# A change to a kernel

A Trainium2 kernel in raw Bass for eight cores. Each change is traced through the code before it is run; then its result is given, and at the end why.

## The inputs

From the reference program:

~~~python
kernel_name = 'mk_flamingo_gated_d1_seqx_r2_7ab65c'
~~~

The reference program's inputs, by name, type and shape, before any split over the cores:

~~~text
x: float32 [4, 1024, 512]
ctx_1024: float32 [4, 2048, 512]
mask_BxS2_ik0: int32 [4, 2048]
g_xattn: float32 [1]
g_ffn: float32 [1]
L0_xattn_Wq: float32 [512, 512]
L0_xattn_bq: float32 [512]
L0_xattn_Wk: float32 [512, 512]
L0_xattn_bk: float32 [512]
L0_xattn_Wv: float32 [512, 512]
L0_xattn_bv: float32 [512]
L0_ffn_m1: float32 [512, 64]
L0_ffn_m2: float32 [64, 32, 64]
L0_ffn_mb: float32 [32, 64]
L0_ffn_w1: float32 [512, 32, 64]
L0_ffn_w2: float32 [64, 32, 512]
L0_ffn_b2: float32 [512]
~~~

## The kernel

This version passes the check below. Parts that the changes do not touch are left out, as marked.

~~~python
from contextlib import ExitStack
import concourse.bass as bass
from concourse import mybir
F32 = mybir.dt.float32
F16 = mybir.dt.float16
I32 = mybir.dt.int32
ACT = mybir.ActivationFunctionType
ALU = mybir.AluOpType
AX_X = mybir.AxisListType.X
P = 128
B, SQ, SKV, D, H = 4, 1024, 2048, 512, 16
CORES = 8
W = D // H
SCALE = float(W) ** -0.5
# ... lines 15 to 17 left out
DFF = D1 * D2
DL = 64
KT = D // P
FT = DFF // P
N = 512
BANKS = 8
HG = P // W
GROUPS = H // HG
CC = SKV // N
JT = SKV // P
ST = N // P
HALF = KT // 2
LN_STEPS = 10
HI0, HI1, LO, MASK_ROW, ONE_ROW, ROWS = 0, W, 2 * W, 3 * W, 3 * W + 1, 3 * W + 2
# ... lines 32 to 42 left out
for _g in range(2, GROUPS):
    _next = [item for c in range(CC) for item in chunk_items(_g, c)]
    LATER += _next[:LEAD] + [("turn", _g - 1)] + _next[LEAD:]
LATER += [("turn", GROUPS - 1)]
def norm_statistics(dve, n, moments, stats, small, step):
    base = LN_STEPS * n
    var_eps, root, inv, tmp, rstd = (small[:, k, :] for k in range(5))
    total, gap, mean = (moments[:, k, :] for k in range(3))
    dve.wait_ge(step, base + 1)
    dve.tensor_tensor(total, stats[:, :, 1], stats[:, :, 4], ALU.add)
    dve.tensor_tensor(gap, stats[:, :, 1], stats[:, :, 4], ALU.subtract)
    dve.tensor_tensor(tmp, stats[:, :, 2], stats[:, :, 5], ALU.add).then_inc(step, 1)
    dve.wait_ge(step, base + 2)
    dve.tensor_scalar(mean, total, 0.5, None, ALU.mult)
    dve.tensor_tensor(inv, gap, gap, ALU.mult)
    dve.tensor_scalar(rstd, tmp, 1.0 / D, EPS, ALU.mult, ALU.add).then_inc(step, 1)
    dve.wait_ge(step, base + 3)
    dve.scalar_tensor_tensor(var_eps, inv, 0.25, rstd, ALU.mult, ALU.add).then_inc(step, 1)
def norm_scale(dve, n, small, sqrt_done, step):
# ... lines 62 to 70 left out
    dve.tensor_scalar(tmp, rstd, -0.5, 1.5, ALU.mult, ALU.add).then_inc(step, 1)
    dve.wait_ge(step, base + 8)
    dve.tensor_tensor(rstd, inv, tmp, ALU.mult).then_inc(step, 1)
def norm_root(act, n, small, sqrt_done, step):
    act.wait_ge(step, LN_STEPS * n + 4)
    act.activation(small[:, 1, :], small[:, 0, :], ACT.Sqrt).then_inc(sqrt_done, 1)
def pair_product(pe, out, left, right, tiles=range(KT), start=True, stop=True):
# ... lines 78 to 83 left out
def project(nc, ident, banks, x, ctxT, mask, WqT, WkT, WvT, bq, bk, stacks, V, maxima, neg_max, shift, shift_loaded, w1, w2,
            w_spilled, spill_stored, g_attn, g_ffn, gate):
    K, Q = stacks
# ... lines 87 to 89 left out
    load_of = {name: n for n, name in enumerate(LOADS)}
    SPLITS = ["k", "c0", "v", "q", "c1", "c2", "c3"]
    split_of = {name: n for n, name in enumerate(SPLITS)}
    PAIR = {"c0": 0, "x": 1, "c1": 0, "c2": 1, "c3": 0}
    STEPS = [("K", 0, m) for m in range(GROUPS)] + [("T", 0, k) for k in range(KT)]
    STEPS += [("V", 0, s) for s in range(ST)] + [("Q", 0, m) for m in range(GROUPS)]
    for kind, c in (("K", 1), ("V", 1), ("K", 2), ("K", 3), ("V", 2), ("V", 3)):
        STEPS += [(kind, c, at) for at in range(ST)]
    assert GROUPS == ST and CC == 4
    def number(kind, c, at):
        return STEPS.index((kind, c, at))
    SPILL_RING = 4
    SPILL_COLS = DFF // 2
    SPILLS = 2 * KT * DFF // SPILL_COLS
    SPILL_F = SPILL_COLS // D
    C3_AT = number("V", 1, ST - 1)
    SPILL_STEPS = [n for n in range(number("K", 1, 1), len(STEPS)) if n not in (C3_AT, C3_AT + 1)][:SPILLS]
# ... lines 107 to 110 left out
    for n, (kind, c, at) in enumerate(STEPS):
# ... lines 112 to 115 left out
    two_step = [n for n, step in enumerate(STEPS) if step[0] != "V"]
    LOS = {n: i for i, n in enumerate(two_step)}
    with ExitStack() as ctx:
        def sb(name, shape, dt):
            return ctx.enter_context(nc.sbuf_tensor(name, shape, dt))
        def sem(name):
            return ctx.enter_context(nc.semaphore(name))
        stage = sb("stage", [P, STAGES, KT, N], F32)
        w_pair = {n: sb(f"w{n}_pair", [P, 2, KT, D], F16) for n in "kvq"}
        w_h, w_l = ({n: w_pair[n][:, i] for n in "kvq"} for i in range(2))
        pair_h = sb("pair_h", [P, 2, KT, N], F16)
        pair_l = sb("pair_l", [P, 2, KT, N], F16)
        out_h = sb("out_h", [P, 2, GROUPS, N], F16)
        out_l = sb("out_l", [P, 2, GROUPS, N], F16)
        bq_f = sb("bq_f", [P, KT], F32)
        bq_s = sb("bq_s", [P, KT], F32)
        bk_f = sb("bk_f", [P, KT], F32)
        mask_i = sb("mask_i", [H * CC, N], I32)
        mask_h = sb("mask_h", [H * CC, N], F16)
        ones_h = sb("ones_h", [H * CC, N], F16)
# ... lines 136 to 179 left out
        def out_buffer(kind, c):
            turn = ["K0", "Q0", "K1", "K2", "K3"].index(f"{kind}{c}")
            before = [None, None, keys_stored[0], queries_stored, keys_stored[1]][turn]
            return turn % 2, before
        with nc.Block() as block:
            @block.sync
            def _(sp):
# ... lines 187 to 200 left out
                def store(out, kind, c, half, sems):
                    buf, _ = out_buffer(kind, c)
                    groups = slice(half * GROUPS // 2, (half + 1) * GROUPS // 2)
                    sp.wait_ge(lo_done, LOS[number(kind, c, groups.stop - 1)] + 1)
                    first, second, third = (out_h, out_h, out_l) if kind == "K" else (out_h, out_l, out_h)
                    for at, src in ((HI0, first), (HI1, second), (LO, third)):
                        for h in range(HG):
                            to = out[at:at + W, groups, h, c * N:(c + 1) * N]
                            sp.dma_start(to, src[h * W:(h + 1) * W, buf, groups]).then_inc(sems[half], 16)
# ... lines 210 to 216 left out
                for n, g in enumerate((g_attn, g_ffn)):
                    sp.dma_start(gate[:, 0, n:n + 1], g.partition_broadcast(P)).then_inc(gates_loaded, 16)
# ... lines 219 to 223 left out
                sp.dma_start(K[ONE_ROW:ONE_ROW + 1].rearrange("o g h t -> o (g h t)"), ones_h[:]).then_inc(rows_stored, 16)
                sp.dma_start(Q[MASK_ROW:MASK_ROW + 1].rearrange("o g h t -> o (g h t)"), ones_h[0:H, :]).then_inc(rows_stored, 16)
                sp.wait_ge(mask_ready, 1)
                sp.dma_start(K[MASK_ROW:MASK_ROW + 1].rearrange("o g h t -> o (g h t)"), mask_h[:]).then_inc(rows_stored, 16)
                store(K, "K", 0, 0, keys_stored[0])
                sp.wait_ge(bank_filled, number("T", 0, KT - 1) + 1)
# ... lines 230 to 232 left out
                store(K, "K", 0, 1, keys_stored[0])
                sp.wait_ge(split_lo["q"], 2)
                load("c3")
                for half in range(2):
                    store(Q, "Q", 0, half, queries_stored)
                for c in range(1, CC):
                    for half in range(2):
                        store(K, "K", c, half, keys_stored[c])
                sp.wait_ge(slot_free, OPEN.index(("turn", 0)) + 1)
                sp.dma_start(Q[ONE_ROW:ONE_ROW + 1, 0].rearrange("o h t -> o (h t)"), shift[:, 0, :]).then_inc(shift_loaded, 16)
# ... lines 243 to 248 left out
            def _(pool):
                pool.memset(ident[:], 0.0).then_inc(ident_zero, 1)
                pool.wait_ge(ident_zero, 1)
                pool.affine_select(out=ident[:], in_=ident[:], compare_op=ALU.not_equal, fill=1.0, base=0,
# ... lines 253 to 255 left out
                def split_lo_of(name):
                    for half in range(2):
                        pool.wait_ge(split_hi, hi_number(name, half) + 1)
                        pool.tensor_tensor(part(split_to(name, pair_l, w_l), half), part(source(name), half),
                                           part(split_to(name, pair_h, w_h), half), ALU.subtract
# ... lines 261 to 269 left out
                def spill_split(n):
                    pool.wait_ge(spill_hi, n + 1)
                    pool.tensor_tensor(part(w_l["q"], n % 2), spill_place(n), part(w_h["q"], n % 2), ALU.subtract
# ... lines 273 to 277 left out
                for i, name in enumerate(("c1", "c2")):
# ... lines 279 to 287 left out
            def _(act):
                def split(name, halves=range(2)):
                    if name == "c1":
                        act.wait_ge(bank_filled, number("V", 0, ST - 1) + 1)
                    elif name == "c2":
                        act.wait_ge(bank_filled, number("Q", 0, GROUPS - 1) + 1)
                    elif name == "c3":
                        act.wait_ge(bank_filled, number("V", 1, ST - 1) + 1)
                    for half in halves:
# ... lines 297 to 300 left out
                        act.activation(part(split_to(name, pair_h, w_h), half), part(source(name), half), ACT.Copy
                                       ).then_inc(split_hi, 1)
                def leave(n):
# ... lines 304 to 311 left out
                    if kind == "V":
                        act.activation(V[:, c * ST + at, :], bank, ACT.Copy).then_inc(values_out, 1)
                        return
                    if kind == "K":
                        ins = act.activation(out_h[:, out_buffer(kind, c)[0], at, :], bank, ACT.Identity, bias=bk_f[:, at:at + 1])
                    elif kind == "Q":
                        ins = act.activation(out_h[:, out_buffer(kind, c)[0], at, :], bank, ACT.Identity, bias=bq_s[:, at:at + 1])
                    else:
                        ins = act.activation(pair_h[:, PAIR["x"], at, :], bank, ACT.Copy)
                    ins.then_inc(hi_done, 1)
                def spill_hi_of(n):
# ... lines 323 to 325 left out
                    act.activation(part(w_h["q"], n % 2), spill_place(n), ACT.Copy).then_inc(spill_hi, 1)
# ... lines 327 to 335 left out
                for n, (kind, c, at) in enumerate(STEPS):
                    leave(n)
                    if (kind, c, at) == ("K", 0, 0):
                        split("v")
                    if (kind, c, at) == ("V", 0, 1):
                        split("q")
                    if (kind, c, at) == ("V", 0, ST - 1):
                        split("c1")
                    if (kind, at) == ("Q", GROUPS - 1):
                        split("c2")
                    if (kind, c, at) == ("V", 1, ST - 1):
                        split("c3")
                    if n in SPILL_STEPS:
                        piece = SPILL_STEPS.index(n)
# ... lines 350 to 352 left out
                    if n == SPILL_STEPS[-1] + 1:
                        spill_store(SPILLS - 1)
                        act.wait_ge(gates_loaded, 16 * 2)
                        act.activation(gate[:, 1, :], gate[:, 0, :], ACT.Tanh)
# ... lines 357 to 359 left out
            def _(dve):
                def weight_lo(name, halves=range(2)):
                    for half in halves:
                        dve.wait_ge(split_hi, hi_number(name, half) + 1)
                        dve.tensor_tensor(part(split_to(name, pair_l, w_l), half), part(source(name), half),
                                          part(split_to(name, pair_h, w_h), half), ALU.subtract).then_inc(split_lo[name], 1)
                def leave(n):
                    kind, c, at = STEPS[n]
                    bank = banks[:, n % RING, :]
                    if kind == "V":
# ... lines 370 to 376 left out
                    if kind == "T":
                        ins = dve.tensor_tensor(pair_l[:, PAIR["x"], at, :], bank, pair_h[:, PAIR["x"], at, :], ALU.subtract)
                    else:
                        buf = out_buffer(kind, c)[0]
                        bias = bk_f if kind == "K" else bq_s
                        ins = dve.scalar_tensor_tensor(out_l[:, buf, at, :], bank, bias[:, at:at + 1], out_h[:, buf, at, :],
                                                       ALU.add, ALU.subtract)
# ... lines 384 to 398 left out
                def norm_rows():
                    rows = source("x")
                    for s in range(ST):
                        wait_loaded(dve, "x", s // HALF)
                        last = dve.bn_stats(stats[:, s, :], rows[:, s, :])
# ... lines 404 to 407 left out
                    for s in range(ST):
                        last = dve.tensor_scalar(rows[:, s, :], rows[:, s, :], moments[:, 2, s:s + 1], small[:, 4, s:s + 1],
                                                 ALU.subtract, ALU.mult)
# ... lines 411 to 415 left out
                dve.tensor_scalar(mask_h[:], mask_i[:], MASKED, -MASKED, ALU.mult, ALU.add).then_inc(mask_ready, 1)
                dve.tensor_scalar(bq_s[:], bq_f[:], SCALE, None, ALU.mult).then_inc(mask_ready, 1)
                norm_rows()
                for n, (kind, c, at) in enumerate(STEPS):
                    if (kind, c, at) == ("V", 0, 1):
# ... lines 421 to 425 left out
                    for i, item in enumerate(items_in[n]):
# ... lines 427 to 433 left out
            def _(pe):
# ... lines 435 to 438 left out
                def leaving(n):
                    if STEPS[n][0] == "V":
                        pe.wait_ge(values_out, sum(step[0] == "V" for step in STEPS[:n + 1]))
                    else:
                        pe.wait_ge(lo_done, LOS[n] + 1)
                def step(n):
# ... lines 445 to 449 left out
                    if kind == "Q" and at == 0:
                        pe.wait_ge(lo_done, LOS[number("T", 0, KT - 1)] + 1)
                        pe.wait_ge(split_lo["q"], 2)
                    elif kind == "V" and (c, at) == (0, 0):
# ... lines 454 to 457 left out
                    if kind == "T":
                        for s in range(ST):
                            last = pe.transpose(bank[:, s * P:(s + 1) * P], source("x")[:, s, cols], ident[:])
                        last.then_inc(bank_filled, 1)
                        return
                    left, right = {"K": (weight("k", cols), moving(f"c{c}")), "Q": (weight("q", cols), moving("x")),
                                   "V": (moving(f"c{c}", cols), weight("v", slice(0, D)))}[kind]
                    items = items_in[n]
                    for k in range(KT):
                        if kind == "K" and at == 0 and k % HALF == 0:
                            pe.wait_ge(split_lo[f"c{c}"], k // HALF + 1)
                        last = pair_product(pe, bank, left, right, [k], start=(k == 0), stop=(k == KT - 1))
                        if k == KT - 1:
                            last.then_inc(bank_filled, 1)
                        for i in items[len(items) * k // KT:len(items) * (k + 1) // KT]:
                            slot(i)
                def first_keys():
                    groups = [slice(m * P, (m + 1) * P) for m in range(GROUPS)]
                    def products(w, pair, half, start=False):
                        for m, cols in enumerate(groups):
# ... lines 478 to 488 left out
                    for m, cols in enumerate(groups):
                        pair_product(pe, banks[:, m, :], weight("k", cols), moving("c0"), range(HALF, KT), start=False
                                     ).then_inc(bank_filled, 1)
                def slot(n):
# ... lines 493 to 496 left out
                    if kind == "turn":
                        pe.wait_ge(neg_max_ready, 1)
                        pe.transpose(bank[:, 0:P], neg_max[:], ident[:]).then_inc(slot_filled, 1)
# ... lines 500 to 505 left out
                        pe.wait_ge(keys_stored[c][0], 16 * STACK_DMAS)
                    pe.matmul(bank, Q[0:ONE_ROW, g, h, s * P:(s + 1) * P], K[0:ONE_ROW, g, h, c * N:(c + 1) * N],
                              start=True, stop=True).then_inc(slot_filled, 1)
                first_keys()
# ... lines 510 to 516 stand in the diff
    QUADS = UNITS // 2
    QUADS_OF = PAIRS // 2
    SCORES = 2 * HG
    SCORE_RING, SLOT_RING, SUM_BANK, O_BANK, DEN_BANK = 3, 2, 5, 6, 7
    SLOT_BANK = SCORE_RING
    LAST_RING = SCORE_RING + 1
    LAST_SCORE = SCORES * PAIRS * (GROUPS - 1)
    assert LAST_SCORE % SCORE_RING == 0
    SPREAD = PAIRS * (GROUPS - 1) - 1
    EVEN = len(LATER) - 1
    items_of = [list(range(EVEN * u // SPREAD, EVEN * (u + 1) // SPREAD)) if u < SPREAD else [] for u in range(UNITS)]
# ... lines 528 to 534 stand in the diff
        return 3 * quad - (quad == QUADS)
    def pool_heads(g):
        return HG - 1 if g < GROUPS - 1 else HG // 2
    def sum_banks(g):
        return banks[:, SUM_BANK + 1 - (HG - pool_heads(g)):SUM_BANK + 1, :]
    with ExitStack() as ctx:
        def sb(name, shape, dt):
            return ctx.enter_context(nc.sbuf_tensor(name, shape, dt))
        def sem(name):
            return ctx.enter_context(nc.semaphore(name))
        probs = sb("probs", [P, 2, 2, HG, N], F32)
# ... lines 546 to 551 stand in the diff
        bv_loaded = sem("bv_loaded")
        bv_scaled = sem("bv_scaled")
        slot_filled = sem("slot_filled")
        slot_free = sem("slot_free")
        neg_max_ready = sem("neg_max_ready")
        scores_ready = sem("scores_ready")
        exp_done = sem("exp_done")
        pv_done = sem("pv_done")
        pool_summed = sem("pool_summed")
# ... lines 561 to 565 left out
        def slot_of(entry):
            return LATER.index(entry)
        with nc.Block() as block:
            @block.sync
            def _(sp):
                def load_shift(g):
                    sp.wait_ge(slot_free, slot_of(("turn", g)) + 1)
                    sp.dma_start(Q[ONE_ROW:ONE_ROW + 1, g].rearrange("o h t -> o (h t)"), shift[:, g, :]).then_inc(shift_loaded, 16)
                def load_weight(to, part, w, groups_done):
                    if groups_done > 0:
                        sp.wait_ge(exp_done, SCORES * PAIRS * groups_done)
                    pieces, _, _, cols = w_spilled.shape
                    sp.dma_start(to.rearrange("p k (m c) -> p (k m) c", c=cols),
                                 w_spilled[w * pieces // 2:(w + 1) * pieces // 2, :, part, :].rearrange("n p c -> p n c")
# ... lines 580 to 589 stand in the diff
                load_shift(2)
                load_weight(w2_h, 0, 1, 2)
# ... lines 592 to 600 stand in the diff
                    total, own = quad_sum[:, quad % 2], pool_heads(quad // QUADS_OF)
                    if quad >= 2:
                        pool.wait_ge(den_done, quad - 1)
                    pool.wait_ge(exp_done, SCORES * (2 * quad + 1))
                    pool.tensor_tensor(total[:, 0:own], probs[:, 0, 0, 0:own], probs[:, 0, 1, 0:own], ALU.add
                                       ).then_inc(pool_summed, 1)
                    pool.wait_ge(exp_done, SCORES * (2 * quad + 1) + HG)
# ... lines 608 to 627 stand in the diff
                    act.wait_ge(pv_done, 2 * PAIRS * (g + 1))
                    act.activation(heads[:, g, :], banks[:, O_BANK, :], ACT.Copy).then_inc(o_copied, 1)
                for u in range(UNITS):
                    quad = u // 2
                    for q in range(SCORES):
                        jj, h = divmod(q, HG)
                        if h == 0 and u >= 2:
                            act.wait_ge(pv_done, 2 * (u - 2) + jj + 1)
                            act.wait_ge(pool_summed, 3 * (quad - 1) + (2 + jj if u % 2 else 1))
                            act.wait_ge(dve_summed, 2 * (u - 2) + jj + 1)
                        act.wait_ge(scores_ready, SCORES * u + q + 1)
                        act.activation(probs[:, u % 2, jj, h, :], banks[:, score_bank(SCORES * u + q), :], ACT.Exp
# ... lines 640 to 645 stand in the diff
            @block.vector
            def _(dve):
                def slot(n):
                    kind, g = LATER[n][:2]
# ... lines 650 to 661 left out
                def add(u, jj):
                    g, p = divmod(u, PAIRS)
                    total, terms = sum_banks(g), probs[:, u % 2, jj, pool_heads(g):HG, :]
                    dve.wait_ge(exp_done, SCORES * u + HG * (jj + 1))
                    if p == 0 and jj == 0:
                        if g > 0:
                            dve.wait_ge(sum_copied, g)
                        dve.tensor_copy(total, terms).then_inc(dve_summed, 1)
                        return
                    dve.wait_ge(dve_summed, 2 * u + jj)
                    dve.tensor_tensor(total, total, terms, ALU.add).then_inc(dve_summed, 1)
                def copy_sum(g):
                    dve.wait_ge(dve_summed, 2 * PAIRS * (g + 1) - (g == GROUPS - 1))
                    if g > 0:
                        dve.wait_ge(den_done, QUADS_OF * g)
                    dve.tensor_copy(quad_sum[:, g % 2, pool_heads(g):HG, :], sum_banks(g)).then_inc(sum_copied, 1)
                dve.memset(selector[:], 0.0).then_inc(zeros_ready, 1)
                dve.wait_ge(zeros_ready, 1)
                for g in range(GROUPS):
                    dve.memset(selector[:, g, g:g + 1], 1.0).then_inc(selector_ready, 1)
                for u in range(UNITS):
                    todo = items_of[u]
                    shares = [min(at, len(todo) // 2 if jj == 0 else len(todo)) for jj, at in enumerate(SHARE_AT)]
                    for at in range(len(todo) + 1):
                        for jj in range(2):
                            if u > 0 and shares[jj] == at:
                                add(u - 1, jj)
                        if at < len(todo):
                            slot(todo[at])
                    if u % PAIRS == 0 and u > 0:
# ... lines 692 to 700 stand in the diff
            @block.tensor
            def _(pe):
                def slot(n):
                    kind, g = LATER[n][:2]
# ... lines 705 to 707 left out
                    if kind == "turn":
                        pe.wait_ge(neg_max_ready, g)
                        pe.transpose(bank[:, 0:P], neg_max[:], ident[:]).then_inc(slot_filled, 1)
                        return
                    _, _, c, h, s = LATER[n]
                    pe.matmul(bank, Q[0:ONE_ROW, g, h, s * P:(s + 1) * P], K[0:ONE_ROW, g, h, c * N:(c + 1) * N],
                              start=True, stop=True).then_inc(slot_filled, 1)
                def scores(u, q):
                    g, p = divmod(u, PAIRS)
                    jj, h = divmod(q, HG)
                    j, n = 2 * p + jj, SCORES * u + q
                    if p == 0 and q == 0:
                        pe.wait_ge(shift_loaded, 16 * (g + 1))
                    if n >= LAST_SCORE + LAST_RING:
                        pe.wait_ge(exp_done, n - LAST_RING + 1)
                    elif n >= LAST_SCORE + SCORE_RING:
                        pe.wait_ge(slot_free, len(LATER))
                    elif n >= SCORE_RING:
                        pe.wait_ge(exp_done, n - SCORE_RING + 1)
                    pe.matmul(banks[:, score_bank(n), :], K[0:ROWS, g, h, j * P:(j + 1) * P], Q[0:ROWS, g, h, :],
                              start=True, stop=True).then_inc(scores_ready, 1)
                def values(u, jj):
                    g, p = divmod(u, PAIRS)
                    pe.wait_ge(exp_done, SCORES * u + HG * (jj + 1))
                    if p == 0 and jj == 0 and g > 0:
                        pe.wait_ge(o_copied, g)
                    for h in range(HG):
                        last = pe.matmul(banks[h * W:(h + 1) * W, O_BANK, :], V[:, 2 * p + jj, g * P + h * W:g * P + (h + 1) * W],
                                         probs[:, u % 2, jj, h, :], start=(p == 0 and jj == 0), stop=(p == PAIRS - 1 and jj == 1))
                    last.then_inc(pv_done, 1)
                def sum_keys(g, terms, heads_of, start, stop):
                    for h in heads_of:
                        last = pe.matmul(banks[h * W:(h + 1) * W, DEN_BANK, :], selector[:, g, :], terms[:, h, :],
                                         start=start, stop=stop)
                    return last
                def denominators(quad):
                    g = quad // QUADS_OF
                    if quad == 0:
                        pe.wait_ge(selector_ready, GROUPS)
                    pe.wait_ge(pool_summed, sums_before(quad + 1))
                    last = sum_keys(g, quad_sum[:, quad % 2], range(pool_heads(g)), quad == 0, False)
                    if quad % QUADS_OF == QUADS_OF - 1:
# ... lines 750 to 752 left out
                for u in range(UNITS):
                    todo = items_of[u]
                    for q in range(SCORES):
# ... lines 756 to 758 left out
                        elif u < SPREAD:
                            for n in todo[len(todo) * q // SCORES:len(todo) * (q + 1) // SCORES]:
                                slot(n)
                        if q % HG == VALUES_AT and u > 0:
                            values(u - 1, q // HG)
                    if u % 2 and u > 1:
                        denominators(u // 2 - 1)
                values(UNITS - 1, 0)
# ... lines 767 to 779 stand in the diff
    HEADS_BANK = [PREP_BANK, 4] + [PREP_BANK] * (ST - 2)
    with ExitStack() as ctx:
        def sb(name, shape, dt):
# ... lines 783 to 794 stand in the diff
        peak = sb("peak", [P, 2, GB], F32)
        is_peak = sb("is_peak", [P, 2, N], F32)
        goes_on = sb("goes_on", [P, N], F32)
        count = sb("count", [P, 2, N], F32)
        relu = sb("relu", [P, 2, N], F32)
        act_f = sb("act_f", [P, 2, N], F32)
        aT_h = sb("aT_h", [P, 2, RT, P], F16)
        aT_l = sb("aT_l", [P, 2, RT, P], F16)
# ... lines 803 to 821 stand in the diff
        prep_filled = sem("prep_filled")
        prep_hi = sem("prep_hi")
        prep_free = sem("prep_free")
# ... lines 825 to 832 stand in the diff
        biased = sem("biased")
        logits_filled = sem("logits_filled")
        mid_filled = sem("mid_filled")
        aT_filled = sem("aT_filled")
# ... lines 837 to 844 left out
        result_ready = sem("result_ready")
        result_stored = [sem(f"result_stored{i}") for i in range(2)]
        def prep_number(s, kind):
            return PREPS * s + kind
# ... lines 849 to 856 stand in the diff
                    sp.dma_start(out[s * P:(s + 1) * P, :], result[:, s % 2, :]).then_inc(result_stored[s % 2], 16)
                for k in range(2):
                    sp.wait_ge(result_stored[k], 16 * ST // 2)
            @block.gpsimd
            def _(pool):
                pool.memset(lr_l[:], 1.0).then_inc(zeros_ready, 1)
# ... lines 863 to 876 stand in the diff
                    pool.tensor_tensor(x1[:, s, :], x1[:, s, :], b2_g[:], ALU.add).then_inc(biased, 1)
            @block.scalar
            def _(act):
                def root(s):
                    norm_root(act, s, small[:, :, s:s + 1], sqrt_done, ln_step)
                def xT_hi(s):
                    act.wait_ge(prep_filled, prep_number(s, AT_XT) + 1)
                    act.activation(xT_h[:, :, s * P:(s + 1) * P], banks[:, PREP_BANK, :].rearrange("p (k t) -> p k t", t=P), ACT.Copy
                                   ).then_inc(prep_hi, 1)
                def lr_hi(s):
                    act.wait_ge(prep_filled, prep_number(s, AT_LR) + 1)
                    act.activation(lr_h[:, s * P:(s + 1) * P], banks[:, PREP_BANK, 0:P], ACT.Copy).then_inc(prep_hi, 1)
                def turned(u):
                    if u < 0:
                        return
                    act.wait_ge(aT_filled, u + 1)
                    if u >= 2:
# ... lines 894 to 907 stand in the diff
                    s, q = divmod(u, QT)
                    turned(u - 1)
                    if s + 1 < ST:
                        if q == 1 and s > 0:
# ... lines 912 to 918 left out
            def _(dve):
                def denominators(s):
# ... lines 921 to 924 left out
                    dve.tensor_scalar(scale[:, 1, s], scale[:, 0, s], gate[:, 1, 0:1], None, ALU.mult).then_inc(scaled, 1)
                def residual(s):
# ... lines 927 to 929 left out
                    dve.tensor_tensor(xn[:, s, :].rearrange("p (h w) -> p h w", w=W), bank.rearrange("p (h w) -> p h w", w=W),
                                      scale[:, 1, s].rearrange("p g h -> p (g h)").unsqueeze(2).to_broadcast([P, H, W]), ALU.mult).then_inc(heads_left, 1)
                    dve.wait_ge(heads_left, s + 1)
                    dve.tensor_tensor(x1[:, s, :], xn[:, s, :], x_f[:, s, :], ALU.add).then_inc(x1_done, 1)
# ... lines 934 to 936 left out
                def norm(s):
                    norm_scale(dve, s, small[:, :, s:s + 1], sqrt_done, ln_step)
                    dve.wait_ge(ln_step, LN_STEPS * s + 9)
                    dve.tensor_scalar(xn[:, s, :], x1[:, s, :], moments[:, 2, s:s + 1], small[:, 4, s:s + 1],
                                      ALU.subtract, ALU.mult).then_inc(ln_step, 1)
                def xT_lo(s):
                    dve.wait_ge(prep_hi, prep_number(s, AT_XT) + 1)
                    dve.tensor_tensor(xT_l[:, :, s * P:(s + 1) * P], banks[:, PREP_BANK, :].rearrange("p (k t) -> p k t", t=P),
                                      xT_h[:, :, s * P:(s + 1) * P], ALU.subtract).then_inc(prep_free, 1)
                def lr_lo(s):
                    dve.wait_ge(prep_hi, prep_number(s, AT_LR) + 1)
                    rows = slice(DL, 2 * DL)
                    dve.tensor_tensor(lr_l[rows, s * P:(s + 1) * P], banks[rows, PREP_BANK, 0:P], lr_h[rows, s * P:(s + 1) * P],
                                      ALU.subtract).then_inc(prep_free, 1)
                def turned(u):
# ... lines 952 to 954 left out
                    dve.tensor_tensor(aT_l[:, u % 2].rearrange("p f t -> p (f t)"), banks[:, 4 + u % 2, :],
                                      aT_h[:, u % 2].rearrange("p f t -> p (f t)"), ALU.subtract).then_inc(aT_lo_done, 1)
                def finish(u):
                    if u < 0 or u % QT != QT - 1:
                        return
                    s = u // QT
# ... lines 961 to 964 left out
                    dve.scalar_tensor_tensor(result[:, s % 2, :], banks[:, Y_BANK, :], gate[:, 1, 1:2], x1[:, s, :],
                                             ALU.mult, ALU.add).then_inc(result_ready, 1)
                def item(u):
# ... lines 968 to 976 left out
                    dve.tensor_tensor_scan(count[:, par, :], goes_on[:], is_peak[:, par, :], 0.0, ALU.mult, ALU.add
# ... lines 978 to 984 left out
                    if u >= 2:
                        dve.wait_ge(aT_filled, u - 1)
                    dve.scalar_tensor_tensor(act_f[:, par, :], count[:, par, :], 1.0, relu[:, par, :],
                                             ALU.is_equal, ALU.mult).then_inc(act_done, 1)
# ... lines 989 to 996 stand in the diff
                residual(1)
                dve.wait_ge(zeros_ready, 3)
                lr_lo(0)
                norm(1)
                dve.wait_ge(b2_loaded, 16)
                dve.tensor_scalar(b2_g[:], b2_f[:], gate[:, 1, 1:2], None, ALU.mult).then_inc(b2_ready, 1)
                for u in range(ITEMS):
                    s, q = divmod(u, QT)
# ... lines 1005 to 1019 left out
            def _(pe):
                bank = banks[:, PREP_BANK, :]
                def turn_den(s):
                    pe.matmul(banks[:, DEN_BANK[s], 0:H], den[:, s * P:(s + 1) * P],
                              ident[:].rearrange("p (h w) -> p w h", w=W)[:, 0:GROUPS, :], start=True, stop=True
                              ).then_inc(den_turned, 1)
                def turn_heads(s):
                    if s > 1:
                        pe.wait_ge(prep_free, prep_number(s, 0))
                    for g in range(GROUPS):
                        last = pe.transpose(banks[:, HEADS_BANK[s], g * P:(g + 1) * P], heads[:, g, s * P:(s + 1) * P], ident[:])
                    last.then_inc(heads_turned, 1)
                def turn_rows(s):
# ... lines 1033 to 1036 left out
                    for k in range(KT):
                        last = pe.transpose(bank[:, k * P:(k + 1) * P], xn[:, s, k * P:(k + 1) * P], ident[:])
                    last.then_inc(prep_filled, 1)
                def controller(s):
                    pe.wait_ge(prep_free, prep_number(s, AT_LR))
                    rows = slice(s * P, (s + 1) * P)
                    pair_product(pe, bank[:, 0:P], lambda k: (m1_h[:, k, :], m1_l[:, k, :]),
                                 lambda k: (xT_h[:, k, rows], xT_l[:, k, rows])).then_inc(prep_filled, 1)
                def item(u):
                    s, q = divmod(u, QT)
                    rows, cols = slice(s * P, (s + 1) * P), slice(q * N, (q + 1) * N)
                    logits = banks[:, u % 2, :]
                    def first():
                        if u >= 2:
                            pe.wait_ge(relu_done, u - 1)
                        pair_product(pe, banks[:, 2 + u % 2, :], lambda k: (xT_h[:, k, rows], xT_l[:, k, rows]),
                                     lambda k: (w1_h[:, k, cols], w1_l[:, k, cols])).then_inc(mid_filled, 1)
# ... lines 1054 to 1063 stand in the diff
                        pe.wait_ge(prep_free, prep_number(s, AT_LR) + 1)
                    if u >= 2:
                        pe.wait_ge(is_peak_done, u - 1)
                    pe.matmul(logits, lr_h[:, rows], m2_1[:, cols], start=True, stop=False)
                    pe.matmul(logits, lr_l[:, rows], m2_2[:, cols], start=False, stop=True).then_inc(logits_filled, 1)
                    if u > 0:
                        first()
                def turn_back(u):
# ... lines 1072 to 1076 left out
                    for a in range(RT):
                        last = pe.transpose(banks[:, 4 + u % 2, a * P:(a + 1) * P], act_f[:, u % 2, a * P:(a + 1) * P], ident[:])
                    last.then_inc(aT_filled, 1)
                def second(u):
                    if u < 0:
                        return
                    s, q = divmod(u, QT)
# ... lines 1084 to 1086 left out
                    def rows_of(w, a):
                        f = q * RT + a
                        return w[:, f * D // DFF, f * D % DFF:f * D % DFF + D]
                    pair_product(pe, banks[:, Y_BANK, :], lambda a: (aT_h[:, u % 2, a, :], aT_l[:, u % 2, a, :]),
                                 lambda a: (rows_of(w2_h, a), rows_of(w2_l, a)), range(RT),
                                 start=(q == 0), stop=(q == QT - 1)).then_inc(w2_done, 1)
# ... lines 1093 to 1098 left out
                pe.wait_ge(m1_ready, 1)
                for u in range(ITEMS):
                    s, q = divmod(u, QT)
# ... lines 1102 to 1114 left out
def build(nc, x, ctxT, mask, g_attn, g_ffn, WqT, bq, WkT, bk, WvT, bv, m1, m2, mb, w1, w2, b2, out):
    with ExitStack() as ctx:
        def sb(name, shape, dt):
            return ctx.enter_context(nc.sbuf_tensor(name, shape, dt))
        ident = sb("ident", [P, P], F32)
        banks = ctx.enter_context(nc.psum_tensor("banks", [P, BANKS, N], F32))
        shift_loaded = ctx.enter_context(nc.semaphore("shift_loaded"))
        K = sb("K_stack", [P, GROUPS, HG, SKV], F16)
        Q = sb("Q_stack", [P, GROUPS, HG, N], F16)
        V = sb("V", [P, JT, D], F32)
        maxima = sb("maxima", [P, GROUPS, ITEMS], F32)
        neg_max = sb("neg_max", [P, P], F32)
        shift = sb("shift", [HG * ST, GROUPS, P], F16)
        w_spilled = nc.dram_tensor("w_spilled", (2 * KT * 2, P, 2, DFF // 2), F16).ap()
        spill_stored = [ctx.enter_context(nc.semaphore(f"spill_stored{i}")) for i in range(2)]
        gate = sb("gate", [P, 2, 2], F32)
        project(nc, ident, banks, x, ctxT, mask, WqT, WkT, WvT, bq, bk, (K, Q), V, maxima, neg_max, shift, shift_loaded, w1, w2,
                w_spilled, spill_stored, g_attn, g_ffn, gate)
        x_f = sb("x_f", [P, ST, D], F32)
# ... lines 1134 to 1148 stand in the diff
    import numpy as _np
    import concourse.bacc as _bacc
    from concourse import mybir as _mybir
    from concourse.bass_utils import run_bass_kernel_spmd as _run
    a = _np.asarray
    shared = {
# ... lines 1155 to 1157 left out
        "bq": a(L0_xattn_bq).reshape(KT, P).T,
        "WkT": a(L0_xattn_Wk).T,
        "bk": a(L0_xattn_bk).reshape(KT, P).T,
        "WvT": a(L0_xattn_Wv).T,
        "bv": a(L0_xattn_bv),
        "m1": a(L0_ffn_m1),
        "m2": a(L0_ffn_m2).reshape(DL, DFF),
        "mb": a(L0_ffn_mb).reshape(1, DFF),
        "w1": a(L0_ffn_w1).reshape(D, DFF),
        "w2": a(L0_ffn_w2).transpose(1, 0, 2).reshape(DFF, D),
        "b2": a(L0_ffn_b2),
    }
    order = ["x", "ctxT", "mask", "g_attn", "g_ffn", "WqT", "bq", "WkT", "bk", "WvT", "bv", "m1", "m2", "mb", "w1", "w2", "b2"]
    rows = a(x).reshape(CORES, N, D)
# ... lines 1172 to 1174 left out
    for core in range(CORES):
        own = {"x": rows[core], "ctxT": ctxT[core * B // CORES], "mask": masks[core * B // CORES], **shared}
        per_core.append({f"in_{name}": _np.ascontiguousarray(own[name]) for name in order})
# ... lines 1178 to 1184 left out
~~~

## The check

Each version is built for the chip and then run in the instruction-level simulator with its race detector on. The run must end, and the outputs must be finite and agree with the reference within bounds. A version can fail by a data race, a semaphore race, a deadlock, NaN or inf, wrong values, a read of memory that it has not written, or a refusal by the build. The simulator fills memory that was never written with NaN and refuses most reads of bytes that still belong to an earlier tile.

## Change 1, to the kernel above

~~~diff
--- before.py
+++ after.py
@@ -510,7 +510,7 @@
                 for n in range(GROUPS, len(STEPS)):
                     step(n)
 def attend(nc, ident, banks, x, bv, stacks, V, maxima, neg_max, shift, shift_loaded, w_spilled, spill_stored,
-           x_f, heads, den, gate, w1_h, w1_l, w2_h, w2_l, m1, m2, m1_f, m2_f, m2_2, const_loaded, m2_hi):
+           x_f, heads, den, gate, w1_h, w1_l, w2_h, w2_l, m1, m2, mb, m1_f, m1_h, m1_l, m2_f, m2_1, m2_2, m1_ready, m2_ready, bias_ready):
     K, Q = stacks
     PAIRS = JT // 2
     UNITS = GROUPS * PAIRS
@@ -528,7 +528,9 @@
     items_of[SPREAD] = [EVEN]
     SHARE_AT, VALUES_AT = (2, 5), 2
     TURN_AT = HG
-    ZERO_AT, HI_AT = UNITS - 5, UNITS - 4
+    ZERO_AT, HI_AT = UNITS - 7, UNITS - 4
+    RESIDUAL_AT = (3, 5, 7, 9)
+    BIAS_HI, BIAS_LO = 0, W
     def score_bank(n):
         return n % SCORE_RING if n < LAST_SCORE else (n - LAST_SCORE) % LAST_RING
     def sums_before(quad):
@@ -546,6 +548,17 @@
         quad_sum = sb("quad_sum", [P, 2, HG, N], F32)
         selector = sb("selector", [P, GROUPS, W], F32)
         bv_f = sb("bv_f", [P, D], F32)
+        mb_f = sb("mb_f", [P, DFF // P], F32)
+        mb_h = sb("mb_h", [P, 2, DFF // P], F16)
+        warm = sb("warm", [P, 1], F32)
+        m1_loaded = sem("m1_loaded")
+        m2_loaded = sem("m2_loaded")
+        mb_loaded = sem("mb_loaded")
+        mb_hi = sem("mb_hi")
+        mb_lo = sem("mb_lo")
+        m1_hi = sem("m1_hi")
+        m2_zeros = sem("m2_zeros")
+        m2_hi = sem("m2_hi")
         zeros_ready = sem("selector_zeros")
         selector_ready = sem("selector_ready")
         x_loaded = sem("x_loaded")
@@ -580,10 +593,11 @@
                                  ).then_inc(w_loaded, 16)
                 sp.dma_start(x_f[:], x.rearrange("(s p) d -> p s d", p=P)).then_inc(x_loaded, 16)
                 sp.dma_start(bv_f[:], bv.partition_broadcast(P)).then_inc(bv_loaded, 16)
+                sp.dma_start(mb_f[:], mb.rearrange("o (p c) -> (o p) c", p=P)).then_inc(mb_loaded, 16)
                 for stored in spill_stored:
                     sp.wait_ge(stored, 16 * w_spilled.shape[0] // 2)
                 for at in (0, DL):
-                    sp.dma_start(m1_f[:, :, at:at + DL], m1.rearrange("(k p) l -> p k l", p=P)).then_inc(const_loaded, 16)
+                    sp.dma_start(m1_f[:, :, at:at + DL], m1.rearrange("(k p) l -> p k l", p=P)).then_inc(m1_loaded, 16)
                 load_weight(w1_l, 1, 0, 0)
                 load_shift(1)
                 load_weight(w1_h, 0, 0, 1)
@@ -592,9 +606,14 @@
                 load_shift(3)
                 sp.wait_ge(exp_done, SCORES * PAIRS * (GROUPS - 1))
                 for at in (0, DL):
-                    sp.dma_start(m2_f[at:at + DL, :], m2).then_inc(const_loaded, 16)
+                    sp.dma_start(m2_f[at:at + DL, :], m2).then_inc(m2_loaded, 16)
+                sp.wait_ge(m2_zeros, 1)
+                sp.wait_ge(mb_lo, 1)
+                for i, at in enumerate((BIAS_HI, BIAS_LO)):
+                    sp.dma_start(m2_2[at:at + 1, :], mb_h[:, i, :]).then_inc(bias_ready, 16)
                 load_weight(w2_l, 1, 1, 3)
                 sp.wait_ge(w_loaded, 16 * 4)
+                sp.wait_ge(bias_ready, 16 * 2)
             @block.gpsimd
             def _(pool):
                 for quad in range(QUADS):
@@ -608,20 +627,27 @@
                     pool.wait_ge(pool_summed, 3 * quad + 1)
                     pool.tensor_tensor(total[:, 0:own], total[:, 0:own], probs[:, 1, 0, 0:own], ALU.add
                                        ).then_inc(pool_summed, 1)
-                    if quad == QUADS - 1:
-                        continue
-                    pool.wait_ge(exp_done, SCORES * (2 * quad + 2))
-                    pool.wait_ge(pool_summed, 3 * quad + 2)
-                    pool.tensor_tensor(total[:, 0:own], total[:, 0:own], probs[:, 1, 1, 0:own], ALU.add
-                                       ).then_inc(pool_summed, 1)
-                    if quad == QUADS - QUADS_OF:
+                    if quad < QUADS - 1:
+                        pool.wait_ge(exp_done, SCORES * (2 * quad + 2))
+                        pool.wait_ge(pool_summed, 3 * quad + 2)
+                        pool.tensor_tensor(total[:, 0:own], total[:, 0:own], probs[:, 1, 1, 0:own], ALU.add
+                                           ).then_inc(pool_summed, 1)
+                    if quad == RESIDUAL_AT[0] - 1:
                         pool.wait_ge(bv_loaded, 16)
                         pool.tensor_scalar(bv_f[:], bv_f[:], gate[:, 1, 0:1], None, ALU.mult).then_inc(bv_scaled, 1)
+                    if quad in RESIDUAL_AT:
                         pool.wait_ge(x_loaded, 16)
                         pool.wait_ge(bv_scaled, 1)
-                    if quad >= QUADS - QUADS_OF:
-                        for s in range(quad - QUADS + QUADS_OF, ST if quad == QUADS - 2 else quad - QUADS + QUADS_OF + 1):
-                            pool.tensor_tensor(x_f[:, s, :], x_f[:, s, :], bv_f[:], ALU.add)
+                        rows = x_f[:, RESIDUAL_AT.index(quad), :]
+                        pool.tensor_tensor(rows, rows, bv_f[:], ALU.add)
+                pool.wait_ge(exp_done, SCORES * UNITS)
+                pool.wait_ge(pool_summed, 3 * QUADS - 1)
+                pool.wait_ge(m2_loaded, 16 * 2)
+                pool.wait_ge(m2_hi, 1)
+                pool.tensor_tensor(m2_1[DL:2 * DL, :], m2_f[DL:2 * DL, :], m2_2[DL:2 * DL, :], ALU.subtract).then_inc(m2_ready, 1)
+                pool.wait_ge(m1_hi, 1)
+                pool.wait_ge(m2_ready, 2)
+                pool.tensor_tensor(m1_l[:], m1_f[:], m1_h[:], ALU.subtract).then_inc(m1_ready, 1)
             @block.scalar
             def _(act):
                 def copy_o(g):
@@ -640,6 +666,14 @@
                                        ).then_inc(exp_done, 1)
                     if u % PAIRS == 0 and u > 0:
                         copy_o(u // PAIRS - 1)
+                    if u == 0:
+                        act.wait_ge(mb_loaded, 16)
+                        act.activation(mb_h[:, 0, :], mb_f[:], ACT.Copy).then_inc(mb_hi, 1)
+                act.wait_ge(m2_loaded, 16 * 2)
+                act.activation(m2_1[0:DL, :], m2_f[0:DL, :], ACT.Copy).then_inc(m2_ready, 1)
+                act.wait_ge(m1_loaded, 16 * 2)
+                act.activation(m1_h[:], m1_f[:], ACT.Copy).then_inc(m1_hi, 1)
+                act.activation(warm[:], ident[:, 0:1], ACT.Sqrt)
                 copy_o(GROUPS - 1)
                 act.wait_ge(den_done, QUADS + 1)
                 act.activation(den[:], banks[:, DEN_BANK, :], ACT.Copy)
@@ -692,9 +726,11 @@
                         copy_sum(u // PAIRS - 1)
                     if u == ZERO_AT:
                         dve.wait_ge(exp_done, SCORES * PAIRS * (GROUPS - 1))
-                        dve.memset(m2_2[0:DL, :], 0.0).then_inc(m2_hi, 1)
+                        dve.memset(m2_2[0:DL, :], 0.0).then_inc(m2_zeros, 1)
+                        dve.wait_ge(mb_hi, 1)
+                        dve.tensor_tensor(mb_h[:, 1, :], mb_f[:], mb_h[:, 0, :], ALU.subtract).then_inc(mb_lo, 1)
                     if u == HI_AT:
-                        dve.wait_ge(const_loaded, 16 * 4)
+                        dve.wait_ge(m2_loaded, 16 * 2)
                         dve.tensor_copy(m2_2[DL:2 * DL, :], m2_f[DL:2 * DL, :]).then_inc(m2_hi, 1)
                 add(UNITS - 1, 0)
                 copy_sum(GROUPS - 1)
@@ -767,13 +803,12 @@
                 denominators(QUADS - 1)
                 values(UNITS - 1, 1)
                 sum_keys(GROUPS - 1, probs[:, 1, 1], range(HG), False, True).then_inc(den_done, 1)
-def ffn(nc, ident, banks, stacks, V, x_f, heads, den, gate, m1_f, m2_f, m2_2, m2_hi, mb, b2,
+def ffn(nc, ident, banks, stacks, V, x_f, heads, den, gate, m1_h, m1_l, m2_1, m2_2, m1_ready, m2_ready, bias_ready, b2,
         w1_h, w1_l, w2_h, w2_l, out):
     QT = DFF // N
     ITEMS = ST * QT
     GB = N // D2
     RT = N // P
-    BIAS_HI, BIAS_LO = 0, W
     AT_XT, AT_LR, PREPS = 0, 1, 2
     PREP_BANK, Y_BANK = 7, 6
     DEN_BANK = [0, 1, 3, 5]
@@ -783,12 +818,10 @@
             return ctx.enter_context(nc.sbuf_tensor(name, shape, dt))
         def sem(name):
             return ctx.enter_context(nc.semaphore(name))
-        mb_f = V[0:2 * W, QT:2 * QT, :].rearrange("p q c -> p (q c)")
         x1 = V[:, 2 * QT:2 * QT + ST, :]
         scale = sb("scale", [P, 2, ST, GROUPS, HG], F32)
         xn = V[:, 2 * QT + ST:2 * QT + 2 * ST, :]
         K, Q = stacks
-        m2_1, mb_h = (K[:, GROUPS - 1, i, :] for i in range(2))
         xT_h, xT_l = (K[:, GROUPS - 1, i, :].rearrange("p (k t) -> p k t", t=N) for i in range(2, 4))
         lr_h = sb("lr_h", [P, N], F16)
         lr_l = sb("lr_l", [P, N], F16)
@@ -803,19 +836,11 @@
         result = sb("result", [P, 2, D], F32)
         b2_f = sb("b2_f", [P, D], F32)
         b2_g = sb("b2_g", [P, D], F32)
-        m1_h = sb("m1_h", [P, KT, 2 * DL], F16)
-        m1_l = sb("m1_l", [P, KT, 2 * DL], F16)
         stats = sb("f_stats", [P, ST, 6], F32)
         moments = sb("f_moments", [P, 3, ST], F32)
         small = sb("f_small", [P, 5, ST], F32)
-        bias_loaded = sem("bias_loaded")
         b2_loaded = sem("b2_loaded")
         zeros_ready = sem("zeros_ready")
-        m1_hi = sem("m1_hi")
-        m1_ready = sem("m1_ready")
-        m2_ready = sem("m2_ready")
-        bias_hi = sem("bias_hi")
-        bias_ready = sem("bias_ready")
         b2_ready = sem("b2_ready")
         heads_turned = sem("heads_turned")
         heads_left = sem("heads_left")
@@ -825,8 +850,6 @@
         den_turned = sem("den_turned")
         inverted = sem("inverted")
         scaled = sem("scaled")
-        warm = sb("warm", [P, 1], F32)
-        attended = sem("attended")
         x1_done = sem("x1_done")
         ln_step = sem("f_ln_step")
         sqrt_done = sem("f_sqrt_done")
@@ -849,8 +872,6 @@
         with nc.Block() as block:
             @block.sync
             def _(sp):
-                for at in (BIAS_HI, BIAS_LO):
-                    sp.dma_start(mb_f[at:at + 1, :], mb).then_inc(bias_loaded, 16)
                 sp.dma_start(b2_f[:], b2.partition_broadcast(P)).then_inc(b2_loaded, 16)
                 for s in range(ST):
                     sp.wait_ge(result_ready, s + 1)
@@ -863,14 +884,6 @@
                 pool.memset(goes_on[:], 1.0).then_inc(zeros_ready, 1)
                 pool.wait_ge(zeros_ready, 2)
                 pool.memset(goes_on[:].rearrange("p (g d) -> p g d", d=D2)[:, :, 0:1], 0.0).then_inc(zeros_ready, 1)
-                pool.wait_ge(zeros_ready, 3)
-                pool.wait_ge(m2_hi, 2)
-                pool.tensor_tensor(m2_1[DL:2 * DL, :], m2_f[DL:2 * DL, :], m2_2[DL:2 * DL, :], ALU.subtract).then_inc(m2_ready, 1)
-                pool.wait_ge(m2_ready, 1)
-                pool.wait_ge(bias_hi, 1)
-                pool.tensor_tensor(m2_2[BIAS_LO:BIAS_LO + 1, :], mb_f[BIAS_LO:BIAS_LO + 1, :],
-                                   mb_h[BIAS_LO:BIAS_LO + 1, :], ALU.subtract).then_inc(bias_ready, 1)
-                pool.wait_ge(bias_ready, 1)
                 pool.wait_ge(b2_ready, 1)
                 for s in range(ST):
                     pool.wait_ge(ln_step, LN_STEPS * (s + 1))
@@ -894,14 +907,8 @@
                         act.wait_ge(w2_done, u - 1)
                     act.activation(aT_h[:, u % 2].rearrange("p f t -> p (f t)"), banks[:, 4 + u % 2, :], ACT.Copy
                                    ).then_inc(aT_hi_done, 1)
-                act.activation(warm[:], ident[:, 0:1], ACT.Sqrt)
-                act.activation(m1_h[:], m1_f[:], ACT.Copy).then_inc(m1_hi, 1)
-                act.wait_ge(bias_loaded, 16 * 2)
-                act.activation(mb_h[BIAS_LO:BIAS_LO + 1, :], mb_f[BIAS_LO:BIAS_LO + 1, :], ACT.Copy).then_inc(bias_hi, 1)
                 root(0)
-                act.activation(m2_1[0:DL, :], m2_f[0:DL, :], ACT.Copy).then_inc(m2_hi, 1)
                 xT_hi(0)
-                act.activation(m2_2[BIAS_HI:BIAS_HI + 1, :], mb_f[BIAS_HI:BIAS_HI + 1, :], ACT.Copy).then_inc(bias_hi, 1)
                 lr_hi(0)
                 root(1)
                 for u in range(ITEMS):
@@ -989,8 +996,6 @@
                 denominators(0)
                 residual(0)
                 norm(0)
-                dve.wait_ge(m1_hi, 1)
-                dve.tensor_tensor(m1_l[:], m1_f[:], m1_h[:], ALU.subtract).then_inc(m1_ready, 1)
                 xT_lo(0)
                 for s in range(1, ST):
                     denominators(s)
@@ -1054,10 +1059,8 @@
                     if u == 0:
                         controller(0)
                         first()
-                        pe.wait_ge(m2_ready, 1)
-                        pe.wait_ge(m2_hi, 3)
-                        pe.wait_ge(bias_hi, 2)
-                        pe.wait_ge(bias_ready, 1)
+                        pe.wait_ge(m2_ready, 2)
+                        pe.wait_ge(bias_ready, 16 * 2)
                     if u == 1:
                         pe.wait_ge(inverted, ST)
                     if q == 0:
@@ -1134,15 +1137,17 @@
         heads = sb("heads", [P, GROUPS, N], F32)
         den = sb("den", [P, N], F32)
         m1_f = sb("m1_f", [P, KT, 2 * DL], F32)
+        m1_h = sb("m1_h", [P, KT, 2 * DL], F16)
+        m1_l = sb("m1_l", [P, KT, 2 * DL], F16)
         m2_f = Q[:, 0:2].rearrange("p g h t -> p (g h t)").bitcast(F32)
         m2_2 = Q[:, 2].rearrange("p h t -> p (h t)")
-        const_loaded = ctx.enter_context(nc.semaphore("const_loaded"))
-        m2_hi = ctx.enter_context(nc.semaphore("m2_hi"))
+        m2_1 = K[:, GROUPS - 1, 0, :]
+        m1_ready, m2_ready, bias_ready = (ctx.enter_context(nc.semaphore(name)) for name in ("m1_ready", "m2_ready", "bias_ready"))
         w1_l = sb("w1_l", [P, KT, DFF], F16)
         w1_h, w2_h, w2_l = (K[:, g] for g in range(3))
         attend(nc, ident, banks, x, bv, (K, Q), V, maxima, neg_max, shift, shift_loaded, w_spilled, spill_stored,
-               x_f, heads, den, gate, w1_h, w1_l, w2_h, w2_l, m1, m2, m1_f, m2_f, m2_2, const_loaded, m2_hi)
-        ffn(nc, ident, banks, (K, Q), V, x_f, heads, den, gate, m1_f, m2_f, m2_2, m2_hi, mb, b2,
+               x_f, heads, den, gate, w1_h, w1_l, w2_h, w2_l, m1, m2, mb, m1_f, m1_h, m1_l, m2_f, m2_1, m2_2, m1_ready, m2_ready, bias_ready)
+        ffn(nc, ident, banks, (K, Q), V, x_f, heads, den, gate, m1_h, m1_l, m2_1, m2_2, m1_ready, m2_ready, bias_ready, b2,
             w1_h, w1_l, w2_h, w2_l, out)
 def kernel(x, ctx_1024, mask_BxS2_ik0, g_xattn, g_ffn, L0_xattn_Wq, L0_xattn_bq, L0_xattn_Wk, L0_xattn_bk,
            L0_xattn_Wv, L0_xattn_bv, L0_ffn_m1, L0_ffn_m2, L0_ffn_mb, L0_ffn_w1, L0_ffn_w2, L0_ffn_b2):
~~~

### Trace

1. Hunks in order.
- `attend` and `ffn` signatures: `mb`, `m1_h`, `m1_l`, `m2_1`, `m1_ready`, `m2_ready`, `bias_ready` move across.
- Constants: `ZERO_AT` 27 → 25, new `RESIDUAL_AT`, and the BIAS rows 0 and 32.
- New tensors `mb_f`, `mb_h`, `warm`, and eight semaphores.
- SP: `mb_f` load; m1 and m2 loads on separate semaphores; bias rows by DMA into `m2_2`; two waits at the end.
- Pool: `continue` becomes an `if`; residual adds at quads 3, 5, 7, 9; tail writes `m2_1[64:128]` and `m1_l`.
- ACT: `mb_h` high after u = 0; tail writes `m2_1[0:64]`, `m1_h`, `warm`.
- DVE: zeros and bias low at u = 25, `m2_hi` at u = 28.
- `ffn`: old preparation and its semaphores go; PE waits `m2_ready` 2 and `bias_ready` 32.
- `build`: new outer tensors; `m2_1` is K group 3, head 0.

2. Constants: GROUPS = 4, HG = 4, PAIRS = 8, UNITS = 32, QUADS = 16, SCORES = 8. `Q[:, 2]` holds 4 × 512 = 2048 columns, so DFF = 2048 and `mb_f` is [128, 16]. The views for `m2_1` (SKV = 2048) and `m2_2` fit.

3. Space in `attend`, bytes per partition. K 65536, Q 16384, V 32768, ident 512, maxima about 1024 (64 items per group), neg_max 512, shift 2048, gate 32: 118816. Then x_f 8192, heads 8192, den 2048, m1_f 2048, m1_h 1024, m1_l 1024, w1_l 16384: 157728. Then probs 32768, quad_sum 16384, selector 512, bv_f 2048, mb_f 64, mb_h 64, warm 32: 209600. The Trainium skill's SBUF page gives about 208 KiB usable, 212992, so about 3.3 KiB remain. In `ffn` the m1 pair only changes owner and `warm` leaves. Space holds.

4. Does the bias land in the right order? `mb.rearrange("o (p c) -> (o p) c", p=P)` puts mb[16p + c] at `mb_f[p, c]`. `sp.dma_start(m2_2[at:at + 1, :], mb_h[:, i, :])` reads 128 rows of 16 fp16 values into one row of 2048, row-major on both sides: column 16p + c gets mb[16p + c]. The element counts match and no cast occurs. The existing `Q[ONE_ROW:ONE_ROW + 1, g]` load from `shift[:, g, :]` has the same form, a strided multi-partition source into one row.

5. Who writes `mb_h` before that? ACT waits `mb_loaded` 16, writes half 0 and raises `mb_hi`. DVE waits `mb_hi` 1, writes half 1 and raises `mb_lo`. SP waits `mb_lo` 1 and `m2_zeros` 1. Half 0 is ordered through `mb_hi` → `mb_lo`, and the memset of rows 0–63 precedes the DMA through `m2_zeros`. The `mb_f` load is issued before any SP wait of this block, so ACT at u = 0 cannot be starved.

6. Is `Q[:, 2]` free at u = 25? DVE waits `exp_done` 8 × 8 × 3 = 192, meaning all scores of groups 0–2 are complete. The score-maximum matmuls of group 2 come before those scores on PE, whose matmuls finish in program order by the Trainium skill's TensorE page. Group 3 uses only `Q[:, 3]`. Free.

7. Can SP stall the others? SP passes 192, loads m2 twice, waits for DVE at u = 25, and DVE there needs only `exp_done` 192 and `mb_hi`. At u = 28 DVE waits `m2_loaded` 32, whose DMAs were issued before SP's new wait. The w2_l load follows and nothing in the exp loop waits for it. No cycle.

8. ACT tail writes `m2_1[0:DL]`, K group 3 head 0, which scores of group 3 read. ACT has by then waited `scores_ready` 8 × 31 + 7 + 1 = 256, the last score. Later PE work (`values`, `sum_keys`) reads V, probs, selector and quad_sum, not K. The weight loads go to K groups 0–2 and to `w1_l`. The write is ordered, and disjoint from Pool's rows 64–127.

9. Pool tail: `exp_done` 256, own sums 3 × 16 − 1 = 47. Increments: fifteen quads give 3 each (45), the last gives 2, so 47; the restructured `if` keeps that. `sums_before(16)` is 48 − 1 = 47 as well. Then `m2_loaded` 32 and `m2_hi` 1 (DVE's copy is now its only increment) order both inputs of the subtract. All three operands are SBUF, starting at partition 64. The bias DMA touches only rows 0 and 32.

10. `m1_l`: Pool waits `m1_hi` 1, raised by ACT after `m1_loaded` 32, so both operands are ready. `m2_ready` has two sources, ACT and Pool, but every wait asks for the total 2; neither increment can be mistaken for the other. ACT's increment depends only on `m2_loaded`, so Pool's wait of 2 ends. `m1_ready` has a single increment and a single wait value.

11. Residual: at quad 2 Pool waits `bv_loaded` and scales `bv_f`; at 3, 5, 7, 9 it waits `x_loaded` and `bv_scaled`, adding to rows 0, 1, 2, 3. All four rows get exactly one add. `gate[:, 1]` was made in `project`. The adds raise no semaphore, but the block ends before `ffn` reads `x_f`, and Pool's later work in order follows them.

12. Removed waits in `ffn`. Pool's `zeros_ready` 3 wait guarded nothing it later reads; DVE retains its own before `lr_lo(0)`, covering lr_l and goes_on. PE takes `m1_ready` before `controller(0)`, then `m2_ready` 2 and `bias_ready` 32 before logits. The former `m2_hi` 3 covered zeros, `m2_2[64:]` and `m2_1[0:64]`: zeros reach PE through the bias DMA, the others through `m2_ready`.

13. Arithmetic: lr_h times `m2_1` gives hi·hi (rows 0–63) plus hi·lo; lr_l times `m2_2` gives ones times the bias rows 0 and 32, zeros elsewhere, plus lo·hi. Identical terms to before.

14. Lifetimes: `mb_h` is released at the end of `attend` after SP's `bias_ready` 32; all other loads have a waiter. Names: `m1_hi`, `warm`, `m1_h` and `m1_l` are removed where they were declared in `ffn`. `attended` goes too; no printed line uses it, and the lines left out cannot be judged.

15. Forecast: no access found unordered. The riskiest new one is ACT's write to `m2_1` over live K group 3; `act.wait_ge(scores_ready, SCORES * u + q + 1)` reaching 256 closes it. The version is expected to pass.

Verdict before the run: it passes the check (chance of passing: 88 in 100).

### Result

The version passed the check. It also gave the right result on a Trainium2 chip.

## Why change 1 passed

A near version failed with a data race:

~~~text
RaceCondition: Serialization hazard (Pool instruction with Q7 core 4 reading SBUF partitions 64-79 then Pool instruction with Q7 core 0 reading SBUF partitions 64-79): the earlier instruction is Pool instruction #101 and engine Pool is only synchronized with Pool instructions through #100 when the current instruction issues; two Q7 cores both reading, or both writing, the same 16 SBUF partitions at the same time can corrupt data and hang the Pool engine (seen on trn2 hardware). Make the Pool engine wait for the earlier instruction's completion before it issues the current one.
Earlier instruction:
[cut]
~~~

From that version to this one:

~~~diff
--- before.py
+++ after.py
@@ -642,8 +642,10 @@
                         pool.tensor_tensor(rows, rows, bv_f[:], ALU.add)
                 pool.wait_ge(exp_done, SCORES * UNITS)
+                pool.wait_ge(pool_summed, 3 * QUADS - 1)
                 pool.wait_ge(m2_loaded, 16 * 2)
                 pool.wait_ge(m2_hi, 1)
                 pool.tensor_tensor(m2_1[DL:2 * DL, :], m2_f[DL:2 * DL, :], m2_2[DL:2 * DL, :], ALU.subtract).then_inc(m2_ready, 1)
                 pool.wait_ge(m1_hi, 1)
+                pool.wait_ge(m2_ready, 2)
                 pool.tensor_tensor(m1_l[:], m1_f[:], m1_h[:], ALU.subtract).then_inc(m1_ready, 1)
             @block.scalar
~~~

The easiest place to break is Pool's tail, where the start partition changes twice. The last sum of quad 15 starts at partition 0, so Q7 core 4 serves partitions 64-79. `pool.tensor_tensor(m2_1[DL:2 * DL, :], ...)` starts at 64, so core 0 serves them. The `m1_l` subtract starts at 0 again.

The rule, from the message, is that two Q7 cores must not both read, or both write, the same 16 partitions at once. The Trainium skill's GPSIMD page adds that consecutive Pool instructions are no barrier between cores.

`pool.wait_ge(pool_summed, 3 * QUADS - 1)` asks for 15 × 3 + 2 = 47, which includes that last sum. Without it the newest own count awaited was `3 * quad + 1` = 46. That fits "only synchronized with Pool instructions through #100". Core 4 first and core 0 second on partitions 64-79 means a start at 0 followed by a start at 64, and in the tail only the last sum and the `m2_1` subtract stand in that order, so #101 is the last sum. `exp_done` 256 orders ACT's work, not Pool's last sum.

`pool.wait_ge(m2_ready, 2)` needs ACT's increment and Pool's own, so the `m2_1` subtract is complete before `m1_l`. The message stops at the first pair; no version with only this wait missing is shown.

Before the change, `pool.wait_ge(zeros_ready, 3)` stood between the start-0 memsets and this subtract, and `m1_l` was made on DVE.

The trace in hindsight. The forecast was right, but no step named the overlap of Q7 cores. Step 9 came nearest: it counted 47 correctly, yet used the wait only as a matching total. Step 10 showed that the wait for 2 ends, not that it separates start 64 from start 0. Step 12 dropped `zeros_ready` 3 without noting that it had stood between start-0 memsets and a start-64 subtract.

Step 3 is false: "shift 2048". The tensor is [16, 4, 128] in F16, 4 × 128 × 2 = 1024 bytes. The sums become 117792, 156704 and 208576, leaving about 4,300 bytes, not "about 3.3 KiB".

The build settles that space holds, and the run settles the bias layout of step 4. Step 3's `maxima` size rested on a left-out ITEMS value.

To carry over. When a Pool compute instruction is moved beside others that start at a different partition, check that Pool waits for its own preceding instruction's completion, or drains explicitly, at each change of start where both read, or both write, the same 16 partitions, even where the buffers are unrelated.
